# A change to a kernel

A Trainium2 kernel in raw Bass. Each change is traced through the code before it is run; then its result is given, and at the end why.

## The inputs

The reference program's inputs, by name, type and shape:

~~~text
L0_attn_x: float32 [16, 256, 128]
L0_attn_W_kv: float32 [128, 32]
L0_attn_g_kv: float32 [32]
L0_attn_W_kdec: float32 [32, 128]
L0_attn_W_vdec: float32 [32, 128]
L0_attn_W_q: float32 [128, 64]
L0_attn_W_qdec: float32 [64, 128]
L0_attn_W_krope: float32 [128, 512]
L0_attn_W_qrope: float32 [64, 512]
L0_attn_W_o: float32 [128, 128]
L0_ffn_router_w: float32 [128, 8]
L0_ffn_router_b: float32 [8]
L0_ffn_routed_w1: float32 [8, 128, 64]
L0_ffn_routed_w3: float32 [8, 128, 64]
L0_ffn_routed_w2: float32 [8, 64, 128]
L0_ffn_shared_w1: float32 [2, 128, 64]
L0_ffn_shared_w3: float32 [2, 128, 64]
L0_ffn_shared_w2: float32 [2, 64, 128]
L1_attn_Wq: float32 [128, 128]
L1_attn_Wk: float32 [128, 128]
L1_attn_Wv: float32 [128, 128]
L1_attn_Wo: float32 [128, 128]
L1_attn_rel_emb: float32 [32, 16]
L1_ffn_gate_w: float32 [8, 128]
L1_ffn_gate_b: float32 [8]
L1_ffn_w1: float32 [8, 512, 128]
L1_ffn_b1: float32 [8, 512]
L1_ffn_w2: float32 [8, 128, 512]
L1_ffn_b2: float32 [8, 128]
L2_attn_Wq: float32 [128, 256]
L2_attn_Wk: float32 [128, 256]
L2_attn_Wv: float32 [128, 256]
L2_attn_Wo: float32 [256, 128]
L2_ffn_gamma_light: float32 [128]
L2_ffn_wq_light: float32 [128, 512]
L2_ffn_wkv_light: float32 [128, 1024]
L2_ffn_wo_light: float32 [512, 128]
L2_ffn_q_routing_token: float32 [128]
L2_ffn_kv_routing_token: float32 [128]
L2_ffn_gamma_heavy: float32 [128]
L2_ffn_wq_heavy: float32 [128, 512]
L2_ffn_wkv_heavy: float32 [1024, 128]
L2_ffn_wo_heavy: float32 [512, 128]
L3_attn_Wqkv_w: float32 [3072, 128]
L3_attn_Wqkv_b: float32 [3072]
L3_attn_Wo_w: float32 [128, 1024]
L3_attn_Wo_b: float32 [128]
L3_attn_ghost: float32 [16]
L3_ffn_index_b: int32 [256]
L3_ffn_index_t: int32 [256]
L3_ffn_sw1: float32 [64, 128]
L3_ffn_sb1: float32 [64]
L3_ffn_sw2: float32 [64, 128]
L3_ffn_sb2: float32 [64]
L3_ffn_sw3: float32 [128, 64]
L3_ffn_sb3: float32 [128]
L3_ffn_s_ln_g: float32 [64]
L3_ffn_s_ln_b: float32 [64]
L3_ffn_sg_w: float32 [1, 128]
L3_ffn_sg_b: float32 [1]
L3_ffn_eg_w: float32 [8, 128]
L3_ffn_eg_b: float32 [8]
L3_ffn_exp_bias: float32 [8]
L3_ffn_ew1: float32 [8, 64, 128]
L3_ffn_eb1: float32 [8, 64]
L3_ffn_ew2: float32 [8, 64, 128]
L3_ffn_eb2: float32 [8, 64]
L3_ffn_ew3: float32 [8, 128, 64]
L3_ffn_eb3: float32 [8, 128]
L3_ffn_sel_ln_g: float32 [64]
L3_ffn_sel_ln_b: float32 [64]
~~~

## The kernel

This version passes the check below. Parts that the changes do not touch are left out, as marked.

~~~python
import math
from contextlib import ExitStack
import numpy as np
import concourse.bass as bass
from concourse import mybir
ALU = mybir.AluOpType
ACT = mybir.ActivationFunctionType
AX = mybir.AxisListType
F32 = mybir.dt.float32
U32 = mybir.dt.uint32
P = 128
BATCH, SEQ, DM = 16, 256, 128
TILES = BATCH * SEQ // P
TOK = BATCH * SEQ
BIG = 1.0e30
LN_EPS = 1e-5
CREDIT = 1
BANK = 512
W_COLS = (5760, 8864)
def rope_tables(dim, heads_rows, content, scale, through=1.0):
# ... lines 21 to 25 left out
    one = np.concatenate([np.full((content, SEQ), through, np.float32), c], 0)
    two = np.concatenate([np.zeros((content, SEQ), np.float32), s], 0)
    pad = np.zeros((P, 2, SEQ), np.float32)
    n = heads_rows * (content + dim)
# ... lines 30 to 41 stand in the diff
    dist = 255 - np.arange(383)
    n = np.maximum(dist, 0)
    large = 16 + (np.log(np.maximum(n, 1).astype(np.float32) / np.float32(16)) / np.float32(math.log(8.0))
                  * np.float32(16)).astype(np.int32)
# ... lines 46 to 54 left out
    before = np.concatenate([(c < q), (c < q + P)], 1).astype(np.float32)
    parts = [
        ("ident", np.eye(P, dtype=np.float32)),
        ("flip", np.ascontiguousarray(np.eye(P, dtype=np.float32)[::-1])),
        ("causal", np.where(c - P > q, np.float32(BIG), np.float32(0.0)).astype(np.float32)),
        ("rope40q", rope_tables(32, 3, 8, -1.0 / math.sqrt(40.0))),
        ("rope40k", rope_tables(32, 3, 8, 1.0, 0.0)),
# ... lines 62 to 68 stand in the diff
    at, out, resident, staged = 0, {}, [], {}
    for name, a in parts:
        if name in STAGED:
            staged[name] = a
            continue
# ... lines 74 to 78 left out
class Core:
# ... lines 80 to 88 left out
        self.bank = [ctx.enter_context(nc.psum_tensor(f"bank{i}", [P, BANK], F32)) for i in range(8)]
# ... lines 90 to 92 left out
    def const(self, name, rows=P):
        if name in STAGED:
            return weight(self, STAGED[name], name)[0:rows, :]
        a, n = self.at[name]
        return self.cst[0:rows, a:a + n]
def place_weights(items, region_cols):
    at, out = 0, {}
    for name, rows, cols in items:
# ... lines 101 to 126 left out
LAYOUT = {k: place_weights(v, W_COLS[k % 2]) for k, v in WEIGHTS.items()}
def weight(core, k, name):
    rows, at, cols = LAYOUT[k][name]
    return core.W[k % 2][0:rows, at:at + cols]
def load_weights(core, eng, k):
    for name, rows, cols in WEIGHTS[k]:
# ... lines 133 to 146 left out
def counter(start):
    total = [start]
# ... lines 149 to 156 left out
def normalize_stage(core, ctx, n, first=False, last=False, unit=False, next_weights=()):
    nc, X, XT = core.nc, core.X, core.XT
    G = 4
    GROUPS = TILES // G
    SQUARES = 8
    LOADS = 4 if first else 0
# ... lines 163 to 165 left out
    with ExitStack() as mem:
# ... lines 167 to 177 left out
        def _(sp):
            give_credit(sp, credited)
            if first:
                sp.dma_start(core.cst[:, :], core.dram["consts"]).then_inc(core.consts_in, 16)
                x = core.dram["x"].rearrange("(t p) d -> p t d", p=P)
                for k in range(LOADS):
                    part = slice(k * TILES // LOADS, (k + 1) * TILES // LOADS)
                    sp.dma_start(X[:, part, :], x[:, part, :]).then_inc(x_loaded[k], 16)
# ... lines 186 to 245 left out
        def _(act):
# ... lines 247 to 249 left out
            if not last:
                for g in range(BY_ACT):
                    act.wait_ge(group_turned, g + 1 + CREDIT)
                    act.activation(XT[:, g * BANK:(g + 1) * BANK], core.bank[g][:, :], ACT.Copy)
# ... lines 254 to 270 stand in the diff
    wk = n if weights_of is None else weights_of
    H, dv, dvp, hps, slots, keys, units = hd.H, hd.dv, hd.dvp, hd.hps, hd.slots, hd.keys, hd.units
    U = len(units)
    LT, LV = (3, 5) if U >= 8 else (2, 3)
    LE = LV - 1 if hd.two_banks else LV
    TAIL = LE + (6 if moments else 3)
# ... lines 277 to 281 left out
    sb = lambda s, shape, dt=F32: mem.enter_context(nc.sbuf_tensor(f"a{n}_{s}", shape, dt))
    with mem:
        mem.callback(retire, core, credited)
        S0, S1, T0, T1, O0, O1, PRE, EPI = core.bank
        sbank, tbank, obank = [S0, S1], [T0, T1], [O0, O1]
        FIRST = [PRE, EPI, O0, O1]
# ... lines 288 to 295 stand in the diff
        sm = [sb(f"sm{i}", [P, BANK]) for i in range(R)] if masked else None
        pr = [sb(f"pr{i}", [P, BANK]) for i in range(R)]
        pt = [sb(f"pt{i}", [P, BANK]) for i in range(R)]
        top = sb("top", [P, 2, H])
        den = sb("den", [P, 2, H])
# ... lines 301 to 305 left out
        B["bias"] = sb("bias", [P, H, SEQ]) if head_bias else None
        S = {}
# ... lines 308 to 312 left out
        steps.alloc(sb, sem, B, S)
# ... lines 314 to 316 left out
        if beside:
            beside.alloc(sem, S)
        S["credits"] = sem("credits")
        if head_bias:
# ... lines 321 to 327 stand in the diff
        NB = steps.kinds.index("v")
        EW = 2 if hd.two_banks else 1
        block = mem.enter_context(nc.Block())
        at_slot = [[] for _ in range(U)]
        for j in range(NS):
            at_slot[j * U // NS].append(j)
        def unit_runs(u):
# ... lines 335 to 353 stand in the diff
            if (u >= 0 and in_pair(i, s)) or (u < 0 and not (isinstance(i, int) and i == 0)):
                return [u]
            return []
        def in_pair(i, s):
            return not (isinstance(i, int) and i == BATCH // 2)
        def ending(i, s, lag):
            return [e for e in range(-4, 4) if end_of(e) == s - lag and lagging(i, s, lag)]
# ... lines 361 to 365 left out
        @block.tensor
        def _(pe):
# ... lines 368 to 388 stand in the diff
                out = S["turned_out%d" % (s % 2)]
                pe.wait_ge(out, i * U + s // 2 + CREDIT)
                for j in range(4):
                    mm = pe.transpose(tbank[s % 2][:, j * P:(j + 1) * P], pr[s % R][:, j * P:(j + 1) * P], ident)
                mm.then_inc(S["turned"], 1)
            def values(i, s):
                b, u = divmod(s % (2 * U), U)
                qt, h0, nh = units[u]
                k0, kw = keys[qt]
                pe.wait_ge(S["turned_out%d" % (s % 2)], i * U + s // 2 + 1 + CREDIT)
                if u == 0:
                    pe.wait_ge(S["step_out"], total(i, 2 * NS, (s // U + 1) * NS) + CREDIT)
                if h0 == 0:
                    e = s // U * 2 + qt
                    pe.wait_ge(S["normed"], total(i, 4, e - (0 if hd.two_banks else 1)) + CREDIT)
                nb = kw // P
                for h in range(h0, h0 + nh):
                    slot, j = divmod(h, hps)
                    ob = obank[slot // 4] if hd.two_banks else obank[qt]
                    o = ob[j * dvp:(j + 1) * dvp, (slot % 4) * P:(slot % 4 + 1) * P]
                    for kb in range(nb):
                        col = ((h - h0) * nb + kb) * P
                        mm = pe.matmul(o, B["v"][b][:, k0 // P + kb, h, :], pt[s % R][:, col:col + P],
                                       start=(kb == 0), stop=(kb == nb - 1))
                mm.then_inc(S["values"], 1)
            def epi_turn(i, e, r):
                ne = (4 * i + e) * EW + r
                if r == 0:
                    pe.wait_ge(S["repeated"], 4 * i + e + 1 + CREDIT)
                    pe.wait_ge(S["residual"], 4 * i + e + CREDIT)
                pe.wait_ge(S["rep_out"], ne + CREDIT)
                for j in range(4):
                    mm = pe.transpose(EPI[:, j * P:(j + 1) * P],
                                      rx[e % RX][:, (r * 4 + j) * hps:(r * 4 + j + 1) * hps, :].rearrange("p a b -> p (a b)"),
                                      ident)
                mm.then_inc(S["rep_turned"], 1)
            def epi_project(i, e):
                pe.wait_ge(S["normed"], 4 * i + e + 1 + CREDIT)
                wo = epilogue.wo
                for j in range(slots):
                    mm = pe.matmul(EPI[:, 0:DM], on[:, j, :], wo[:, j * DM:(j + 1) * DM],
                                   start=(j == 0), stop=(j == slots - 1))
                mm.then_inc(S["projected"], 1)
            def step(i, b, j, first=False):
                seq = 2 * i + b
                pe.wait_ge(S["step_out"], (max(j - len(FIRST) + 1, 0) if first else seq * NS + j) + CREDIT)
                if j == 0:
                    pe.wait_ge(S["x_copied"], seq + 1 + CREDIT)
# ... lines 437 to 460 stand in the diff
            dve.wait_ge(core.weights_in[wk], loaded_count(wk))
            for b in range(2):
                dve.memset(B["v"][b][:, :, :, :], 0.0).then_inc(S["v_zero"], 1)
            def mask(i, s):
                b, u = divmod(s % (2 * U), U)
                qt, h0, nh = units[u]
                k0, kw = keys[qt]
                dve.wait_ge(S["scores"], i * 2 * U + s + 1 + CREDIT)
                if masked:
                    dve.wait_ge(S["probs"], total(i, 2 * U, s - R + 1) + CREDIT)
                    carry_waits(core, dve)
                    m0 = SEQ - kw
                    for h in range(nh):
                        mk = B["bias"][:, h0 + h, m0:SEQ] if head_bias else causal[:, m0:SEQ]
                        ins = dve.tensor_tensor_reduce(
                            sm[s % R][:, h * kw:(h + 1) * kw], sbank[s % 2][:, h * kw:(h + 1) * kw], mk,
                            1.0, 3.0e38, ALU.add, ALU.min, top[:, qt, h0 + h:h0 + h + 1])
                    ins.then_inc(S["masked"], 1)
                else:
                    dve.tensor_reduce(top[:, qt, h0:h0 + nh],
                                      sbank[s % 2][:, :].rearrange("p (h k) -> p h k", k=kw), AX.X, ALU.min
                                      ).then_inc(S["masked"], 1)
            def turn_out(i, s):
                dve.wait_ge(S["turned"], i * 2 * U + s + 1 + CREDIT)
                dve.wait_ge(S["values"], total(i, 2 * U, s - R + 1) + CREDIT)
                dve.tensor_copy(pt[s % R][:, :], tbank[s % 2][:, :]).then_inc(S["turned_out0"], 1)
            def recip(i, e):
                qt = e % 2
                dve.wait_ge(S["probs"], i * 2 * U + end_of(e) + 1 + CREDIT)
                dve.wait_ge(S["repeated"], total(i, 4, e - 1) + CREDIT)
                if ghost:
                    dve.tensor_tensor(rden[:, qt, :], den[:, qt, :], weight(core, wk, ghost), ALU.add).then_inc(S["ghosted"], 1)
                    dve.wait_ge(S["ghosted"], 4 * i + e + 1 + CREDIT)
                    dve.reciprocal(rden[:, qt, :], rden[:, qt, :]).then_inc(S["recip"], 1)
                else:
                    dve.reciprocal(rden[:, qt, :], den[:, qt, :]).then_inc(S["recip"], 1)
            def norm(i, e):
                qt = e % 2
                dve.wait_ge(S["values"], i * 2 * U + end_of(e) + 1 + CREDIT)
                dve.wait_ge(S["rep_out"], (4 * i + e + 1) * EW + CREDIT)
# ... lines 501 to 529 left out
            def step(i, b, j, first=False):
                seq = 2 * i + b
                if steps.engine[j] == "dve":
                    dve.wait_ge(S["step_mm"], seq * NS + j + 1 + CREDIT)
                    if first and steps.engine[j - 1] == "act":
                        dve.wait_ge(S["step_out"], j + CREDIT)
# ... lines 536 to 542 stand in the diff
                    steps.dve(dve, core, B, S, FIRST[j % len(FIRST)] if first else PRE, j, b % 2, seq).then_inc(S["step_out"], 1)
# ... lines 544 to 554 stand in the diff
                for v in lagging(i, s, LT):
                    if v % 2 == 0:
                        turn_out(i, v)
                for e in ending(i, s, 1):
                    recip(i, e)
                if moments:
                    for e in ending(i, s, LE + 5):
                        keep_moments(i, e)
                    for e in ending(i, s, LE + 4):
                        tile_aggregate(i, e)
                    for e in ending(i, s, LE + 3):
                        tile_stats(i, e)
                for e in ending(i, s, LE + 2):
                    residual(i, e)
                for e in ending(i, s, LE + 1):
                    norm(i, e)
                if in_pair(i, s):
                    for j in at_slot[s % U][-1:]:
                        step(i, s // U + 1, j)
            slots_of_pair(dve, slot)
        @block.scalar
        def _(act):
# ... lines 577 to 579 left out
            def probs(i, s):
                b, u = divmod(s % (2 * U), U)
                qt, h0, nh = units[u]
                k0, kw = keys[qt]
                act.wait_ge(S["masked"], i * 2 * U + s + 1 + CREDIT)
                act.wait_ge(S["turned"], total(i, 2 * U, s - R + 1) + CREDIT)
                if u in (0, per_qt[0]):
                    e = s // U * 2 + qt
                    act.wait_ge(S["recip"], total(i, 4, e - 1) + CREDIT)
                src = sm[s % R] if masked else sbank[s % 2]
                for h in range(nh):
                    ins = act.activation(pr[s % R][:, h * kw:(h + 1) * kw], src[:, h * kw:(h + 1) * kw], ACT.Exp,
                                         bias=top[:, qt, h0 + h:h0 + h + 1], scale=-1.0,
                                         accum_out=den[:, qt, h0 + h:h0 + h + 1])
                ins.then_inc(S["probs"], 1)
            def turn_out(i, s):
                act.wait_ge(S["turned"], i * 2 * U + s + 1 + CREDIT)
                act.wait_ge(S["values"], total(i, 2 * U, s - R + 1) + CREDIT)
                act.activation(pt[s % R][:, :], tbank[s % 2][:, :], ACT.Copy).then_inc(S["turned_out1"], 1)
            def rep_out(i, e, r):
                act.wait_ge(S["rep_turned"], (4 * i + e) * EW + r + 1 + CREDIT)
                if r == 0:
                    act.wait_ge(S["normed"], 4 * i + e + CREDIT)
                act.activation(rt[:, 4 * r:4 * r + 4, :].rearrange("p a b -> p (a b)"), EPI[:, :],
                               ACT.Copy).then_inc(S["rep_out"], 1)
            def step(i, b, j, first=False):
# ... lines 606 to 617 stand in the diff
                        beside.act(act, S, i, s)
                if in_pair(i, s):
                    for j in at_slot[s % U][:-1]:
                        step(i, s // U + 1, j)
                for v in lagging(i, s, LT):
                    if v % 2 == 1:
                        turn_out(i, v)
                for r in range(EW):
                    for e in ending(i, s, LE - (EW - 1 - r)):
                        rep_out(i, e, r)
                if in_pair(i, s):
                    for j in at_slot[s % U][-1:]:
                        step(i, s // U + 1, j)
            slots_of_pair(act, slot)
        @block.gpsimd
        def _(pool):
            def copy_x(i, b):
                seq = 2 * i + b
                pool.wait_ge(S["step_mm"], total(i, 2 * NS, (b - 1) * NS) + CREDIT)
                carry_waits(core, pool)
                steps.copy_x(pool, core, B, S, b % 2, seq)
                pool.tensor_copy(B["xs"][b % 2][:, :], XT[:, bass.ds(seq * SEQ, SEQ)]).then_inc(S["x_copied"], 1)
# ... lines 640 to 646 stand in the diff
                    r = steps.rank(j)
                    rows = hd.rows(c0)
                    pool.wait_ge(S["step_out"], seq * NS + j + 1 + CREDIT)
                    dst = (B["q"][b % 2] if kind == "q" else B["k"])[0:rows, c0, :]
                    if kind == "k":
                        pool.wait_ge(S["k_spread"], seq * NK + CREDIT)
                    tt = B["tt"][j % 2]
                    pool.tensor_tensor(dst, tt[0:rows, 0, :], tt[0:rows, 1, :], ALU.add).then_inc(S["rope_added"], 1)
                if kind == "k":
                    if steps.roped:
                        pool.wait_ge(S["rope_added"], seq * NR + r + 1 + CREDIT)
# ... lines 658 to 668 stand in the diff
                pool.wait_ge(S["rep_turned"], total(i, 4 * EW, (e - RX + 1) * EW) + CREDIT)
                carry_waits(core, pool)
                pool.tensor_copy(rx[e % RX][:, :, :], rden[:, e % 2, :].unsqueeze(2).to_broadcast([P, H, dvp])
# ... lines 672 to 677 left out
            def slot(i, s):
                for e in ending(i, s, 1):
                    repeat(i, e)
                if in_pair(i, s):
                    b, u = divmod(s, U)
                    for j in at_slot[u]:
# ... lines 684 to 690 stand in the diff
    return ap.rearrange("p t d -> p (t d)")
class Steps:
    roped = False
# ... lines 694 to 707 left out
class RotarySteps(Steps):
    roped = True
    def __init__(self, stage):
        self.kinds = ["q", "k", "v"]
        self.engine = ["dve"] * 3
# ... lines 713 to 716 left out
        if self.kinds[j] in "qk":
# ... lines 718 to 723 left out
    def dve(self, dve, core, B, S, PRE, j, b, seq):
        if self.kinds[j] in "qk":
            table = core.const("rope8" + self.kinds[j])
            return dve.tensor_tensor(B["tt"][j % 2][:, :, :].rearrange("p a b -> p (a b)"), PRE[:, :], table, ALU.mult)
        return value_out(dve, B, PRE, b, 8, 16)
# ... lines 729 to 733 left out
    def dve(self, dve, core, B, S, i, e, xt, y):
        dve.tensor_tensor(xt, y, xt, ALU.add).then_inc(S["residual"], 1)
def bias_setup_stage(core, ctx, bias):
# ... lines 737 to 742 left out
    with ExitStack() as mem:
        mem.callback(retire, core, credited)
        rows = mem.enter_context(nc.sbuf_tensor("bias_rows_sb", [16, 383], F32))
# ... lines 746 to 763 left out
        def _(sp):
            give_credit(sp, credited)
            sp.wait_ge(rows_out, 1 + CREDIT)
            sp.dma_start(scratch, rows[:, :]).then_inc(rows_stored, 16)
            sp.wait_ge(rows_stored, 16 + CREDIT)
            window = bass.AP(scratch.tensor, 0, [[1, P], [383, 16], [1, SEQ]])
            sp.dma_start(bias, window).then_inc(bias_in, 16)
# ... lines 771 to 776 left out
def l1_attention(core, ctx, next_weights=()):
    hd = Heads(16, 8, 8, [(0, P), (0, SEQ)], causal=True)
    attention_stage(core, ctx, 2, hd, RotarySteps(2), Epilogue(weight(core, 2, "l1_wo")),
                    next_weights=next_weights, head_bias=True)
class PlainSteps(Steps):
# ... lines 782 to 786 left out
        self.kinds = ["q"] * n + ["k"] * n + ["v"] * nv
        self.engine = ["act"] * n + ["act"] * n + ["dve"] * nv
# ... lines 789 to 797 left out
    def pe(self, pe, core, B, S, PRE, j, b, seq):
        kind = self.kinds[j]
        w = weight(core, self.stage, self.names["qkv".index(kind)])
        if kind in "qk":
# ... lines 802 to 813 left out
        t, part = divmod(r, per)
        return pe.matmul(PRE[:, :], B["xs"][b][:, t * P:(t + 1) * P], w[:, part * BANK:(part + 1) * BANK],
                         start=True, stop=True)
# ... lines 817 to 823 stand in the diff
        act.wait_ge(S["bias_scaled"], 1 + CREDIT)
        for c in range(c0, c1):
            bias = B["nbq"][:, c:c + 1] if q else weight(core, self.stage, self.biases[1])[:, c:c + 1]
            ins = act.activation(dst[:, c, :], PRE[:, (c - c0) * SEQ:(c - c0 + 1) * SEQ], ACT.Identity,
                                 bias=bias, scale=self.scale if q else 1.0)
        return ins
    def dve(self, dve, core, B, S, PRE, j, b, seq):
        H = self.vwidth // self.dv
        if self.nv == 1:
            return value_out(dve, B, PRE, b, self.dv, H)
        r = j - self.kinds.index("v")
        per = self.nv // 2
        t, part = divmod(r, per)
        h0, h1 = part * BANK // self.dv, (part + 1) * BANK // self.dv
        dst = B["v"][b][:, t, h0:h1, :].rearrange("p h d -> p (h d)")
        if self.biases:
            bv = weight(core, self.stage, self.biases[2])[:, part * BANK:(part + 1) * BANK]
            return dve.tensor_tensor(dst, PRE[:, :], bv, ALU.add)
        if self.value_scale is not None:
            return dve.tensor_scalar(dst, PRE[:, :], self.value_scale[:, bass.ds(seq, 1), t], None, ALU.mult)
        return dve.tensor_copy(dst, PRE[:, :])
def l2_attention(core, ctx, next_weights=()):
    hd = Heads(16, 16, 16, [(0, P), (0, SEQ)], causal=True)
    steps = PlainSteps(4, ("l2_wq", "l2_wk", "l2_wv"), 256, 256, 16, -1.0 / math.sqrt(8.0))
# ... lines 848 to 853 left out
    def dve(self, dve, core, B, S, i, e, xt, y):
        dve.tensor_tensor(B["yb"][:, :], y, self.bo, ALU.add).then_inc(S["epilogue"], 1)
        dve.wait_ge(S["epilogue"], 4 * i + e + 1 + CREDIT)
        dve.tensor_tensor(xt, B["yb"][:, :], xt, ALU.add).then_inc(S["residual"], 1)
def l3_attention(core, ctx, next_weights=()):
    hd = Heads(16, 64, 64, [(0, P), (0, SEQ)], causal=True)
    steps = PlainSteps(6, ("l3_wq", "l3_wk", "l3_wv"), 1024, 1024, 64, -1.0 / 8.0, biases=("l3_bq", "l3_bk", "l3_bv"))
    attention_stage(core, ctx, 6, hd, steps, BiasedEpilogue(weight(core, 6, "l3_wo"), weight(core, 6, "l3_bo")),
                    next_weights=next_weights, ghost="l3_ghost")
class LatentSteps(Steps):
    roped = True
    def __init__(self, rkv, F):
        self.kinds = ["pre"] + ["q"] * 6 + ["k"] * 6 + ["v"]
        self.engine = ["dve"] * 14
# ... lines 868 to 875 left out
    def before(self, dve, core, B, S):
        for b in range(2):
            dve.tensor_copy(B["table"][b][:, SEQ:], core.const("rope40k")[:, SEQ:]).then_inc(S["sines"], 1)
# ... lines 879 to 882 left out
    def pe(self, pe, core, B, S, PRE, j, b, seq):
        kind = self.kinds[j]
# ... lines 885 to 900 left out
    def dve(self, dve, core, B, S, PRE, j, b, seq):
        kind = self.kinds[j]
        if kind == "pre":
            return dve.tensor_tensor(B["table"][b][:, 0:SEQ], PRE[:, 0:SEQ], core.const("rope40k")[:, 0:SEQ], ALU.add)
        if kind == "v":
            for t in range(2):
                ins = dve.tensor_scalar(B["v"][b][:, t, :, 0:8], PRE[:, t * P:(t + 1) * P].rearrange("p (h d) -> p h d", d=8),
                                        self.rkv[:, bass.ds(seq * 2 + t, 1)], None, ALU.mult)
            return ins
        c = self.chunks_of[j][0]
        m = min(640, (c + 1) * 120) - c * 120
        if kind == "k":
            dve.wait_ge(S["sines"], 2 + CREDIT)
            dve.wait_ge(S["step_out"], seq * self.count + 1 + CREDIT)
        table = B["table"][b][0:m, :] if kind == "k" else core.const("rope40q", m)
        return dve.tensor_tensor(B["tt"][j % 2][0:m, :, :].rearrange("p a b -> p (a b)"), PRE[0:m, :], table, ALU.mult)
def fold_stage(core, ctx, F):
    nc, bank = core.nc, core.bank
# ... lines 919 to 951 left out
def latent_stage(core, ctx, KV, rkv):
# ... lines 953 to 957 left out
    with ExitStack() as mem:
# ... lines 959 to 987 left out
        def _(dve):
            with dve.Fori(0, BATCH // 2) as i:
                for b in range(2):
                    s = 2 * i + b
                    dve.wait_ge(kv_mm, s + 1 + CREDIT)
                    dst = KV[:, bass.ds(2 * s, 2), :]
# ... lines 994 to 1007 left out
def l0_attention(core, ctx, next_weights=()):
    with ExitStack() as mem:
        KV = mem.enter_context(core.nc.sbuf_tensor("KV", [P, TILES + 4, 32], F32))
# ... lines 1011 to 1015 left out
        hd = Heads(16, 40, 8, [(0, P), (0, SEQ)], causal=True)
# ... lines 1017 to 1020 left out
def gate_stage(core, ctx, n, w, m, dve_part, act_part, outs, setup=None):
# ... lines 1022 to 1028 left out
    with ExitStack() as mem:
        mem.callback(retire, core, credited)
        LT = mem.enter_context(nc.sbuf_tensor(f"g{n}_LT", [m, TOK], F32))
        sb = lambda s, shape, dt=F32: mem.enter_context(nc.sbuf_tensor(f"g{n}_{s}", shape, dt))
        B = {"logits": core.bank[0][:, 0:TILES * m].rearrange("p (t e) -> p t e", e=m), "sb": sb}
# ... lines 1034 to 1121 left out
        dve.tensor_tensor(B["one"][:, :, :], over(iota, SH, 1), over(B["idxf"][:, :, 0], SH, 2), ALU.is_equal).then_inc(dve_done, 1)
# ... lines 1123 to 1132 left out
        dve.tensor_tensor(B["one"][:, :, :], B["one"][:, :, :], over(B["p1"][:, :], SH, 2), ALU.mult).then_inc(dve_done, 1)
# ... lines 1134 to 1136 left out
        dve.tensor_tensor(gates[:, :, :], B["one"][:, :, :], B["two"][:, :, :], ALU.add).then_inc(ready, 1)
# ... lines 1138 to 1141 left out
def l0_ffn(core, ctx, next_weights=()):
# ... lines 1143 to 1145 left out
    with ExitStack() as mem:
        mem.callback(retire, core, credited)
        sb = lambda s, shape, dt=F32: mem.enter_context(nc.sbuf_tensor(f"f0_{s}", shape, dt))
# ... lines 1149 to 1153 left out
        spread = [sb(f"spread{i}", [P, 4, BANK]) for i in range(2)]
        gate_rows = nc.dram_tensor("gate_rows", (8, TOK), F32, kind="Internal").ap()
        rows_stored, gates_in = sem("rows_stored"), [sem(f"gates_in{i}") for i in range(2)]
        B = {"stat": sb("stat", [P, 4, 6]), "mv": sb("mv", [P, 4, 2])}
# ... lines 1158 to 1162 left out
        bank = core.bank
# ... lines 1164 to 1215 left out
        def _(dve):
            with dve.Fori(0, 4) as i:
                for g in range(2):
                    for p in range(PAIRS):
# ... lines 1220 to 1222 left out
                        dst = prod[u % 2][:, :] if p < 4 else hid[g][:, p, :]
# ... lines 1224 to 1279 left out
SORTED = 40
def l1_places(core, ctx, win, gate, R, x_sorted):
    nc, bank = core.nc, core.bank
# ... lines 1283 to 1286 left out
    FILLS = 4
    with ExitStack() as mem:
        mem.callback(retire, core, credited)
        sb = lambda s, shape, dt=F32: mem.enter_context(nc.sbuf_tensor(f"p1_{s}", shape, dt))
        tot, before = sb("tot", SH), [sb(f"before{i}", SH) for i in range(2)]
        n, full, tiles, part, start, shift = (sb("n", [P, 8]), sb("full", [P, 8, TILES]), sb("tiles", [P, 8]),
                                              sb("part", [P, 8, 8]), sb("start", [P, 8]), sb("shift", [P, 8]))
        past, expert, place = sb("past", [P, SORTED, 8]), sb("expertf", [P, SORTED]), sb("placef", [P, TILES])
        pos = sb("pos", SH)
        rows = x_sorted.shape[0] // FILLS
# ... lines 1297 to 1364 left out
            dve.tensor_copy(R["place"][:, :], place[:, :])
def l1_ffn(core, ctx, next_weights=()):
# ... lines 1367 to 1370 left out
    x_sorted = nc.dram_tensor("x_sorted", (ROWS, DM), F32, kind="Internal").ap()
    y_sorted = nc.dram_tensor("y_sorted", (SORTED * P, DM), F32, kind="Internal").ap()
# ... lines 1373 to 1456 left out
                def turn(i, t):
                    pe.wait_ge(h_out, 8 * i + t + 1 + CREDIT)
                    pe.wait_ge(hidden, 8 * i + max(t - 1, 0) + CREDIT)
                    for c in range(4):
                        mm = pe.transpose(TB[t % 2][:, c * P:(c + 1) * P], h[t % 2][:, c * P:(c + 1) * P], ident)
                    mm.then_inc(h_turned, 1)
# ... lines 1463 to 1533 left out
SELT = NSEL // P
# ... lines 1535 to 1541 left out
        sb = lambda s, shape, dt=F32: mem.enter_context(nc.sbuf_tensor(f"sel_{s}", shape, dt))
# ... lines 1543 to 1569 left out
def l3_ffn(core, ctx, next_weights=()):
# ... lines 1571 to 1575 left out
    ident, bank = core.const("ident"), core.bank
    with ExitStack() as outer:
        osb = lambda s, shape, dt=F32: outer.enter_context(nc.sbuf_tensor(f"f3_{s}", shape, dt))
        M = {"jcol": osb("jcol", [P, SELT]), "jrow": osb("jrow", [P, NSEL])}
        U = osb("U", [P, NZ, HF])
# ... lines 1581 to 1809 left out
        with ExitStack() as mem:
# ... lines 1811 to 1815 left out
            place = [sb(f"place{i}", [P, SELT, BANK]) for i in range(2)]
# ... lines 1817 to 1829 left out
            def _(pool):
                with pool.Fori(0, GR // 2) as i:
                    for g in range(2):
                        G = 2 * i + g
# ... lines 1834 to 1841 left out
            def _(pe):
                with pe.Fori(0, GR // 2) as i:
                    for g in range(2):
                        G = 2 * i + g
# ... lines 1846 to 1851 left out
                    for g in range(2):
                        G = 2 * i + g
# ... lines 1854 to 1868 left out
            def _(act):
                with act.Fori(0, GR // 2) as i:
                    for g in range(2):
                        G = 2 * i + g
# ... lines 1873 to 1876 left out
            def _(dve):
                def place_set(i, g):
                    G = 2 * i + g
# ... lines 1880 to 1885 left out
                with dve.Fori(0, GR // 2) as i:
                    place_set(i, 0)
                    place_set(i, 1)
                    for g in range(2):
                        G = 2 * i + g
# ... lines 1891 to 1908 left out
class Descent:
    PER_PAIR = 7
    def __init__(self, core, mem):
        sb = lambda s, cols: mem.enter_context(core.nc.sbuf_tensor(f"d_{s}", [2 * BATCH, cols], F32))
        self.s, self.t, self.junk = sb("s", SEQ), sb("t", SEQ), sb("junk", SEQ)
        self.smax, self.na, self.nm, self.S, self.L = [sb(n, 1) for n in ("smax", "na", "nm", "S", "L")]
# ... lines 1915 to 1921 left out
    def has(self, i, s):
        return not isinstance(i, int) and s < self.PER_PAIR
    def dve(self, dve, S, i, s):
        m = self.PER_PAIR * i - self.PER_PAIR + s
        dve.wait_ge(S["logged"], m + CREDIT)
        dve.tensor_scalar(self.na[:, :], self.L[:, :], self.nm[:, :], self.logk, ALU.subtract, ALU.subtract
                          ).then_inc(S["na_ready"], 1)
        dve.wait_ge(S["na_ready"], m + 1 + CREDIT)
        dve.tensor_scalar(self.nm[:, :], self.smax[:, :], self.na[:, :], -1.0, ALU.min, ALU.mult
                          ).then_inc(S["low_ready"], 1)
        dve.tensor_scalar(self.t[:, :], self.s[:, :], self.na[:, :], None, ALU.min).then_inc(S["shifted"], 1)
# ... lines 1933 to 1983 left out
def routing_finish(core, ctx, D, VS, SQ):
# ... lines 1985 to 1988 left out
    with ExitStack() as mem:
        mem.callback(retire, core, credited)
        sb = lambda s, shape, dt=F32: mem.enter_context(nc.sbuf_tensor(f"r_{s}", shape, dt))
        sc, u, sel = [sb(n, [R, SEQ]) for n in ("sc", "u", "sel")]
        ones = sb("ones", [R, P])
        row = [sb(f"row{i}", [R, SEQ]) for i in range(2)]
# ... lines 1995 to 1997 left out
        (na_ready, scored, exped, selected, turned, turned_out,
         spread, row_ready, owned, tied, counted, ranked, picked, scaled, credits) = [sem(n) for n in (
             "na_ready", "scored", "exped", "selected",
             "turned", "turned_out", "spread", "row_ready", "owned", "tied", "counted", "ranked", "picked", "scaled", "credits")]
        before, ident = core.const("before"), core.const("ident")
        bank = core.bank
# ... lines 2004 to 2008 left out
        def _(pe):
# ... lines 2010 to 2014 left out
            with pe.Fori(0, BATCH // 2) as i:
                for b in range(2):
# ... lines 2017 to 2019 left out
                    pe.matmul(bank[2 + b][:, 0:SEQ], ones[:, :], row[b][:, :], start=True, stop=True
                              ).then_inc(spread, 1)
        @block.gpsimd
        def _(pool):
            pool.wait_ge(exped, 1 + CREDIT)
            with pool.Fori(0, BATCH // 2) as i:
                for b in range(2):
                    pool.wait_ge(spread, 2 * i + CREDIT)
# ... lines 2028 to 2031 left out
        def _(act):
            act.wait_ge(scored, 1 + CREDIT)
            act.activation(sc[:, :], D.t[:, :], ACT.Exp).then_inc(exped, 1)
        @block.vector
        def _(dve):
# ... lines 2037 to 2039 left out
            dve.tensor_scalar(D.na[:, :], D.L[:, :], D.nm[:, :], D.logk, ALU.subtract, ALU.subtract).then_inc(na_ready, 1)
            dve.wait_ge(na_ready, 1 + CREDIT)
            dve.tensor_scalar(D.t[:, :], D.s[:, :], D.na[:, :], 0.0, ALU.subtract, ALU.min).then_inc(scored, 1)
# ... lines 2043 to 2050 left out
            with dve.Fori(0, BATCH // 2) as i:
                dve.wait_ge(ranked, 2 * i + CREDIT)
                for b in range(2):
                    dve.wait_ge(spread, 2 * i + b + 1 + CREDIT)
# ... lines 2055 to 2086 left out
    def dve(self, dve, core, B, S, i, e, xt, y):
        t = 4 * i + e
        dve.tensor_scalar(B["yb"][:, :], y, self.factors[:, bass.ds(t, 1)], None, ALU.mult).then_inc(S["epilogue"], 1)
        dve.wait_ge(S["epilogue"], t + 1 + CREDIT)
        dve.tensor_tensor(xt, B["yb"][:, :], xt, ALU.add).then_inc(S["residual"], 1)
def l2_ffn(core, ctx, next_weights=()):
    with ExitStack() as mem:
        VS = mem.enter_context(core.nc.sbuf_tensor("VS", [P, BATCH + 1, 2], F32))
        SQ = mem.enter_context(core.nc.sbuf_tensor("SQ", [P, TILES], F32))
        D = Descent(core, mem)
# ... lines 2097 to 2108 left out
        core = Core(nc, ctx, dram)
        normalize_stage(core, ctx, 0, first=True, next_weights=(0, 1))
        l0_attention(core, ctx)
        normalize_stage(core, ctx, 1, next_weights=(2,))
        l0_ffn(core, ctx)
        normalize_stage(core, ctx, 2, next_weights=(3,))
        l1_attention(core, ctx)
        normalize_stage(core, ctx, 3, next_weights=(4,))
        l1_ffn(core, ctx)
        normalize_stage(core, ctx, 4, next_weights=(5,))
        l2_attention(core, ctx)
        normalize_stage(core, ctx, 5, next_weights=(6,))
        l2_ffn(core, ctx)
        normalize_stage(core, ctx, 6, next_weights=(7,))
# ... lines 2123 to 2125 left out
        normalize_stage(core, ctx, 8, last=True)
def spaced(a, H, dv, dvp):
    n = a.shape[1]
    out = np.zeros((H, dvp, n), np.float32)
    out[:, :dv] = a.reshape(H, dv, n)
# ... lines 2131 to 2136 stand in the diff
    o = {}
    head_cat = lambda c, r: np.concatenate([c.reshape(-1, 16, 8), r.reshape(-1, 16, 32)], 2).reshape(-1, 640)
    zero = lambda rows, d: np.zeros((rows, 16 * d), np.float32)
    o["l0_wkv"], o["l0_wkvT"], o["l0_wqT"] = v["L0_attn_W_kv"], v["L0_attn_W_kv"].T, v["L0_attn_W_q"].T
# ... lines 2141 to 2166 left out
    o["l1_multiples"] = np.arange(0, TOK, P, dtype=np.float32).reshape(1, 32)
    o["l1_iota"] = np.arange(SORTED, dtype=np.float32).reshape(1, SORTED)
    for k in "qkv":
        o[f"l2_w{k}"] = v[f"L2_attn_W{k}"]
# ... lines 2171 to 2193 stand in the diff
    o["l3_s1"] = np.concatenate([v["L3_ffn_sw1"].T, v["L3_ffn_sw2"].T], 1)
    o["l3_sb"] = row("L3_ffn_sb1", "L3_ffn_sb2")
    o["l3_s3"], o["l3_sb3"] = v["L3_ffn_sw3"].T, row("L3_ffn_sb3")
# ... lines 2197 to 2230 left out
~~~

## The check

Each version is built for the chip and then run in the instruction-level simulator with its race detector on. The run must end, and the outputs must be finite and agree with the reference within bounds. A version can fail by a data race, a semaphore race, a deadlock, NaN or inf, wrong values, a read of memory that it has not written, or a refusal by the build. The simulator fills memory that was never written with NaN and refuses most reads of bytes that still belong to an earlier tile.

## Change 1, to the kernel above

~~~diff
--- before.py
+++ after.py
@@ -30,12 +30,12 @@
     pad[:n, 0] = np.tile(one, (heads_rows, 1)) * np.float32(scale)
     pad[:n, 1] = np.tile(two, (heads_rows, 1)) * np.float32(scale)
     return pad.reshape(P, 2 * SEQ)
-def head_rows(D):
-    hpc = P // D
-    m = np.zeros((P, hpc), np.float32)
-    for h in range(hpc):
-        m[h * D:(h + 1) * D, h] = 1.0
-    return m
+def head_rows(D, tile_rows):
+    n = tile_rows // D
+    m = np.zeros((P // tile_rows, tile_rows, n), np.float32)
+    for h in range(n):
+        m[:, h * D:(h + 1) * D, h] = 1.0
+    return m.reshape(P, n)
 def shape_constants():
     q = np.arange(P)[:, None]
     c = np.arange(2 * P)[None, :]
@@ -62,7 +62,7 @@
         ("content40", np.tile(np.pad(np.tile(np.arange(40) < 8, 3), (0, P - 120)).astype(np.float32), (P, 1))),
         ("rope8q", rope_tables(8, 16, 0, -1.0 / math.sqrt(8.0))),
         ("rope8k", rope_tables(8, 16, 0, 1.0)),
-        ("heads40", head_rows(40)), ("heads8", head_rows(8)), ("heads16", head_rows(16)), ("heads64", head_rows(64)),
+        ("heads40", head_rows(40, P)), ("heads8", head_rows(8, 32)), ("heads16", head_rows(16, 64)),
         ("bucket", onehot), ("future", neg), ("logk", logk), ("before", before),
         ("iota8", np.tile(np.arange(8, dtype=np.float32), (P, 1))),
     ]
@@ -254,17 +254,31 @@
 class Heads:
     def __init__(self, H, D, dv, keys, causal=False):
         self.H, self.D, self.dv, self.causal = H, D, dv, causal
-        self.hpc = P // D
+        self.tile_rows = 32 if D <= 8 else 64 if D <= 16 or D == 64 else P
+        self.hpt = self.tile_rows // D
+        self.tiles = P // self.tile_rows
+        self.hpc = self.tiles * self.hpt
         self.chunks = -(-H // self.hpc)
         self.dvp = 32 if dv <= 32 else 64
         self.hps = P // self.dvp
         self.slots = H // self.hps
         self.keys = keys
-        self.units = [(qt, h, BANK // keys[qt][1]) for qt in range(2)
-                      for h in range(0, H, BANK // keys[qt][1])]
+        self.units = []
+        for qt in range(2):
+            nh = BANK // keys[qt][1]
+            firsts = list(range(0, H, nh))
+            if self.tiles > 1 and nh == 2:
+                firsts = [8 * g + f for g in range(H // 8) for f in (0, 4, 2, 6)]
+            self.units += [(qt, h, nh) for h in firsts]
         self.two_banks = self.slots > 4
     def rows(self, c):
         return min(self.hpc, self.H - c * self.hpc) * self.D
+    def place(self, h):
+        if self.hpt == 1:
+            return h // 8 * 4 + h % 4, h % 8 // 4 * self.tile_rows, self.tile_rows, 0
+        c, k = divmod(h, self.hpc)
+        t, i = divmod(k, self.hpt)
+        return c, t * self.tile_rows, self.rows(c) if self.tiles == 1 else self.tile_rows, i
 def attention_stage(core, ctx, n, hd, steps, epilogue, moments=True,
                     next_weights=(), head_bias=False, ghost=None, weights_of=None, beside=None):
     nc, X, XT = core.nc, core.X, core.XT
@@ -288,8 +302,9 @@
         B = {}
         B["xs"] = [sb(f"xs{i}", [P, SEQ]) for i in range(2)]
         B["q"] = [sb(f"q{i}", [P, hd.chunks, SEQ]) for i in range(2)]
-        B["k"] = sb("k", [P, hd.chunks, SEQ])
-        B["kx"] = [sb(f"kx{i}", [P, H, SEQ]) for i in range(2)]
+        spread = hd.hpt > 1
+        B["k"] = sb("k", [P, hd.chunks, SEQ]) if spread else None
+        B["kx"] = [sb(f"kx{i}", [P, min(H, hd.chunks * hd.hpt), SEQ]) for i in range(2)]
         B["v"] = [sb(f"v{i}", [P, 2, H, dvp]) for i in range(2)]
         masked = hd.causal
         R = 4
@@ -321,7 +336,7 @@
             bias_setup_stage(core, ctx, B["bias"][:, :, :])
         ident = core.const("ident")
         causal = core.const("causal")
-        hmask = core.const(f"heads{hd.D}")
+        hmask = core.const(f"heads{hd.D}") if spread else None
         NS = steps.count
         NK = steps.kinds.count("k")
         NR = NK + steps.kinds.count("q")
@@ -335,19 +350,19 @@
             qt, h0, nh = units[u]
             h = h0
             while h < h0 + nh:
-                c = h // hd.hpc
-                m = min(h0 + nh, (c + 1) * hd.hpc) - h
-                yield h, m, c
+                i = hd.place(h)[3]
+                m = min(h0 + nh - h, hd.hpt - i)
+                yield h, m
                 h += m
         def end_of(e):
             return (e // 2) * U + last_of[e % 2]
         def slots_of_pair(eng, slot):
-            for s in range(2 * U):
+            for s in range(0, 2 * U, 2):
                 slot(0, s)
             with eng.Fori(1, BATCH // 2) as i:
-                for s in range(2 * U):
+                for s in range(0, 2 * U, 2):
                     slot(i, s)
-            for s in range(TAIL):
+            for s in range(0, TAIL, 2):
                 slot(BATCH // 2, s)
         def lagging(i, s, lag):
             u = s - lag
@@ -368,21 +383,28 @@
             pe.wait_ge(core.weights_in[wk], loaded_count(wk))
             def scores(i, s):
                 b, u = divmod(s % (2 * U), U)
-                qt, h0, nh = units[u]
-                k0, kw = keys[qt]
                 read = S["masked"] if masked else S["probs"]
-                pe.wait_ge(read, total(i, 2 * U, s - 1) + CREDIT)
+                pe.wait_ge(read, total(i, 2 * U, s) + CREDIT)
                 if u == 0:
-                    pe.wait_ge(S["k_spread"], (2 * i + b + 1) * NK + CREDIT)
+                    if spread:
+                        pe.wait_ge(S["k_spread"], (2 * i + b + 1) * NK + CREDIT)
                     pe.wait_ge(S["step_out"], (2 * i + b) * NS + NB + CREDIT)
                     if steps.roped:
                         pe.wait_ge(S["rope_added"], (2 * i + b + 1) * NR + CREDIT)
-                for h, m, c in unit_runs(u):
-                    rows = hd.rows(c)
-                    mm = pe.matmul(sbank[s % 2][:, (h - h0) * kw:(h - h0 + m) * kw],
-                                   B["q"][b][0:rows, c, qt * P:(qt + 1) * P],
-                                   B["kx"][b][0:rows, h:h + m, k0:k0 + kw], start=True, stop=True)
-                mm.then_inc(S["scores"], 1)
+                runs = [list(unit_runs(u + j)) for j in range(2)]
+                for n in range(max(len(r) for r in runs)):
+                    for j in range(2):
+                        if n >= len(runs[j]):
+                            continue
+                        qt, h0, nh = units[u + j]
+                        k0, kw = keys[qt]
+                        h, m = runs[j][n]
+                        c, r0, rows, x = hd.place(h)
+                        mm = pe.matmul(sbank[j][:, (h - h0) * kw:(h - h0 + m) * kw],
+                                       B["q"][b][r0:r0 + rows, c, qt * P:(qt + 1) * P],
+                                       B["kx"][b][r0:r0 + rows, c * hd.hpt + x:c * hd.hpt + x + m, k0:k0 + kw], start=True, stop=True)
+                        if n == len(runs[j]) - 1:
+                            mm.then_inc(S["scores"], 1)
             def turn(i, s):
                 b, u = divmod(s % (2 * U), U)
                 pe.wait_ge(S["probs"], i * 2 * U + s + 1 + CREDIT)
@@ -437,24 +459,30 @@
                 steps.pe(pe, core, B, S, FIRST[j % len(FIRST)] if first else PRE, j, b % 2, seq).then_inc(S["step_mm"], 1)
             for j in range(NS):
                 step(0, 0, j, True)
-            def slot(i, s):
-                if in_pair(i, s):
-                    scores(i, s)
-                for v in lagging(i, s, LT):
-                    turn(i, v)
-                if in_pair(i, s):
-                    for j in at_slot[s % U][:-1]:
-                        step(i, s // U + 1, j)
-                for v in lagging(i, s, LV):
-                    values(i, v)
-                for e in ending(i, s, LE + 2):
-                    epi_project(i, e)
-                for r in range(EW):
-                    for e in ending(i, s, LE - (EW - 1 - r)):
-                        epi_turn(i, e, r)
-                if in_pair(i, s):
-                    for j in at_slot[s % U][-1:]:
-                        step(i, s // U + 1, j)
+            def slot(i, first):
+                both = (first, first + 1)
+                if in_pair(i, first):
+                    scores(i, first)
+                for s in both:
+                    for v in lagging(i, s, LT):
+                        turn(i, v)
+                for s in both:
+                    if in_pair(i, s):
+                        for j in at_slot[s % U][:-1]:
+                            step(i, s // U + 1, j)
+                for s in both:
+                    for v in lagging(i, s, LV):
+                        values(i, v)
+                for s in both:
+                    for e in ending(i, s, LE + 2):
+                        epi_project(i, e)
+                    for r in range(EW):
+                        for e in ending(i, s, LE - (EW - 1 - r)):
+                            epi_turn(i, e, r)
+                for s in both:
+                    if in_pair(i, s):
+                        for j in at_slot[s % U][-1:]:
+                            step(i, s // U + 1, j)
             slots_of_pair(pe, slot)
         @block.vector
         def _(dve):
@@ -536,7 +564,7 @@
                     if steps.kinds[j] == "v":
                         dve.wait_ge(S["v_zero"], 2 + CREDIT)
                         dve.wait_ge(S["values"], total(i, 2 * U, (b - 1) * U) + CREDIT)
-                    if steps.kinds[j] == "k" and not steps.roped:
+                    if spread and steps.kinds[j] == "k" and not steps.roped:
                         dve.wait_ge(S["k_spread"], seq * NK + CREDIT)
                     if steps.roped and steps.kinds[j] in "qk":
                         dve.wait_ge(S["rope_added"], seq * NR + max(steps.rank(j) - 1, 0) + CREDIT)
@@ -544,11 +572,15 @@
             steps.before(dve, core, B, S)
             for j in range(NS):
                 step(0, 0, j, True)
-            def slot(i, s):
-                if in_pair(i, s):
-                    mask(i, s)
-                    if beside and beside.has(i, s):
-                        beside.dve(dve, S, i, s)
+            def slot(i, first):
+                for s in (first, first + 1):
+                    if in_pair(i, s):
+                        mask(i, s)
+                        if beside and beside.has(i, s):
+                            beside.dve(dve, S, i, s)
+                for s in (first, first + 1):
+                    rest(i, s)
+            def rest(i, s):
                 if in_pair(i, s):
                     for j in at_slot[s % U][:-1]:
                         step(i, s // U + 1, j)
@@ -606,12 +638,15 @@
                 seq = 2 * i + b
                 if steps.engine[j] == "act":
                     act.wait_ge(S["step_mm"], seq * NS + j + 1 + CREDIT)
-                    if steps.kinds[j] == "k":
+                    if spread and steps.kinds[j] == "k":
                         act.wait_ge(S["k_spread"], seq * NK + CREDIT)
                     steps.act(act, core, B, S, FIRST[j % len(FIRST)] if first else PRE, j, b % 2, seq).then_inc(S["step_out"], 1)
             for j in range(NS):
                 step(0, 0, j, True)
-            def slot(i, s):
+            def slot(i, first):
+                for s in (first, first + 1):
+                    one(i, s)
+            def one(i, s):
                 if in_pair(i, s):
                     probs(i, s)
                     if beside and beside.has(i, s):
@@ -640,7 +675,7 @@
             def step(i, b, j):
                 seq = 2 * i + b
                 kind = steps.kinds[j]
-                if kind not in "qk":
+                if kind not in "qk" or not spread:
                     return
                 c0, c1 = steps.chunks_of[j]
                 if steps.roped:
@@ -658,11 +693,12 @@
                     else:
                         pool.wait_ge(S["step_out"], seq * NS + j + 1 + CREDIT)
                     for c in range(c0, c1):
-                        a, z, rows = c * hd.hpc, min(H, (c + 1) * hd.hpc), hd.rows(c)
+                        rows = hd.rows(c)
+                        n = min(hd.hpt, H - c * hd.hpc)
                         ins = pool.tensor_tensor(
-                            B["kx"][b % 2][0:rows, a:z, :],
-                            B["k"][0:rows, c:c + 1, :].to_broadcast([rows, z - a, SEQ]),
-                            hmask[0:rows, 0:z - a].unsqueeze(2).to_broadcast([rows, z - a, SEQ]), ALU.mult)
+                            B["kx"][b % 2][0:rows, c * hd.hpt:c * hd.hpt + n, :],
+                            B["k"][0:rows, c:c + 1, :].to_broadcast([rows, n, SEQ]),
+                            hmask[0:rows, 0:n].unsqueeze(2).to_broadcast([rows, n, SEQ]), ALU.mult)
                     ins.then_inc(S["k_spread"], 1)
             def repeat(i, e):
                 pool.wait_ge(S["recip"], 4 * i + e + 1 + CREDIT)
@@ -684,7 +720,10 @@
                         step(i, b + 1, j)
                     if u == U // 2:
                         copy_x(i, b + 2)
-            slots_of_pair(pool, slot)
+            def pair(i, first):
+                for s in (first, first + 1):
+                    slot(i, s)
+            slots_of_pair(pool, pair)
 def total(i, each, k):
     return max(i * each + k, 0) if isinstance(i, int) else i * each + k
 def joined(ap):
@@ -817,7 +856,7 @@
     def act(self, act, core, B, S, PRE, j, b, seq):
         c0, c1 = self.chunks_of[j]
         q = self.kinds[j] == "q"
-        dst = B["q"][b] if q else B["k"]
+        dst = B["q"][b] if q else B["kx"][b] if B["k"] is None else B["k"]
         if not self.biases:
             return act.activation(dst[:, c0:c1, :].rearrange("p c t -> p (c t)"), PRE[:, :], ACT.Copy,
                                   scale=self.scale if q else 1.0)
@@ -2131,6 +2170,9 @@
     return out.reshape(-1, P, n).transpose(1, 0, 2).reshape(P, -1)
 def half_swapped(a, H, d):
     return a.reshape(a.shape[0], H, 2, d // 2)[:, :, ::-1].reshape(a.shape)
+def paired(a):
+    n = a.shape[1]
+    return a.reshape(a.shape[0], n // 512, 2, 4, 64).transpose(0, 1, 3, 2, 4).reshape(a.shape[0], n)
 def chunked(a):
     return a.reshape(-1, P, a.shape[1]).transpose(1, 0, 2).reshape(P, -1)
 def lay_out(v):
@@ -2171,23 +2213,23 @@
     o["l2_wo"] = spaced(v["L2_attn_Wo"], 16, 16, 32)
     for s, kind in (("l", "light"), ("h", "heavy")):
         o[f"l2_g{s}"] = v[f"L2_ffn_gamma_{kind}"].reshape(P, 1)
-        o[f"l2_wq{s}"] = v[f"L2_ffn_wq_{kind}"]
+        o[f"l2_wq{s}"] = paired(v[f"L2_ffn_wq_{kind}"])
         wkv = v[f"L2_ffn_wkv_{kind}"]
         if s == "l":
             k, w = wkv[:, 0:512], wkv[:, 512:1024]
         else:
             w = wkv.T.reshape(P, 8, 2, 64)
             k, w = w[:, :, 0].reshape(P, 512), w[:, :, 1].reshape(P, 512)
-        o[f"l2_wk{s}"], o[f"l2_wv{s}"] = k, w
+        o[f"l2_wk{s}"], o[f"l2_wv{s}"] = paired(k), w
         o[f"l2_wo{s}"] = chunked(v[f"L2_ffn_wo_{kind}"])
     tok = np.zeros((P, 64), np.float32)
     tok[:, 15], tok[:, 31] = v["L2_ffn_q_routing_token"], v["L2_ffn_kv_routing_token"]
     o["l2_tok"] = tok
     w, bias = v["L3_attn_Wqkv_w"].T, v["L3_attn_Wqkv_b"]
     for j, k in enumerate("qkv"):
-        o[f"l3_w{k}"] = w[:, j * 1024:(j + 1) * 1024]
-        b = bias[j * 1024:(j + 1) * 1024]
-        o[f"l3_b{k}"] = b.reshape(1, 1024) if k == "v" else b.reshape(8, P).T
+        part, b = w[:, j * 1024:(j + 1) * 1024], bias[j * 1024:(j + 1) * 1024].reshape(1, 1024)
+        o[f"l3_w{k}"] = part if k == "v" else paired(part)
+        o[f"l3_b{k}"] = b if k == "v" else paired(b).reshape(8, P).T
     o["l3_wo"] = chunked(v["L3_attn_Wo_w"].T)
     o["l3_bo"], o["l3_ghost"] = v["L3_attn_Wo_b"].reshape(1, P), v["L3_attn_ghost"].reshape(1, 16)
     row = lambda *names: np.concatenate([v[s].reshape(-1) for s in names]).reshape(1, -1)
~~~

### Trace

1. Hunks in diff order.
- `head_rows`: takes `tile_rows`; columns per tile, not per chunk. `heads64` leaves the constants.
- `Heads`: `tile_rows`, `hpt`, `tiles`, a new unit order, and `place`.
- Buffers: `kx` is now sized `min(H, chunks*hpt)`; `B["k"]` and `hmask` vanish where `hpt` is 1.
- `unit_runs` follows row tiles; `slots_of_pair` steps by 2.
- `scores` fills both score banks, waiting `total(i, 2*U, s)`.
- PE, DVE, ACT and Pool slots now cover two units.
- `k_spread` waits are gated by `spread`; Pool spreads `n` columns.
- `PlainSteps.act` writes `kx[b]` directly where `k` is None.
- `paired` permutes the wq, wk and bias columns of the 64-wide heads.

2. Mask constants. `head_rows(8, 32)` is (4,32,4) reshaped to [128,4], ones at row 32t+8i+r, column i. `head_rows(16, 64)` is [128,4]; `head_rows(40, P)` is (1,128,3), as before. Whether an unseen line still names `heads64` or states mask widths cannot be read; `STAGED` is left out.

3. Geometry. D=8: 32 rows, hpt 4, tiles 4, hpc 16, chunks 1. D=16: 64, 4, 2, 8, 2. D=40: 128, 3, 1, 3, 6. D=64 with H=16: 64, 1, 2, 2, 8. With H=16, `kx` is 4, 8, 16 and 8 blocks. For D=40, head 15 gives c=5, x=0, index 15, the last block. Do Pool's writes cover it? c=5: `n = min(3, 16-15)` = 1, block 15. Covered.

4. Do q and k meet at the right head? D=8, h=6: t=1, i=2, rows 32..63, kx column 2, whose mask keeps rows 48..55; head 6 lives in rows 48..55. D=64, h=5: c=1, r0=64. `paired` places (g,t,j) at (g,j,t), so chunk 1 holds head 1 then head 5. The bias gets the same permutation and `reshape(8, P).T`. Values stay unpermuted and `values` still uses h.

5. Row tiles and banks. Matmuls from different row tiles may overlap, and the Trainium skill's tensor tiling and PSUM pages make a shared bank between row tiles a collision. Units for H=16: qt0 starts 0,4,8,12; qt1 starts 0,4,2,6,8,12,10,14. D=64, unit 0: heads 0-3, all r0=0, bank 0; unit 4: heads 4-7, r0=64, bank 1. qt1 pair (2,6): tiles 0 and 1. D=16: h%8<4 is tile 0, the same split. D=8: (8,12) are tiles 2 and 3, one run each. No bank sees two row tiles within a pair. Bases 0/32/64/96 with 32 rows and 0/64 with 64 rows are legal. D=40 keeps base 0; its runs are 3+1 and 2+2 heads, and 3*128 columns fit.

6. Bank reuse. `pe.wait_ge(read, total(i, 2 * U, s) + CREDIT)` at s=2 needs reads of units 0 and 1, hence both banks free. `read` is `probs` where unmasked, so ACT's reads are covered. Each unit increments `scores` on its last run. With interleaved runs, might unit u+1 increment before u? Run counts are equal in each pair (2/2 for D=40 qt0, 4/4 for four-head units at D=64). For D=40 qt1, (0,1) is one run, (2,3) has i=2, hence two; the pair is (0,4,...) only if `tiles > 1`, so here it is units 0 and 2: 1 run against 2. Unit 0 ends first, in order. The pair h0=4,6: (4,5) one run, (6,7) one. Pair 8,10: (8) i=2 gives two runs, (10,11) i=1 gives one. There unit j=1 ends at n=0, while unit j=0 ends at n=1.

7. Follow that pair. Order: n=0 j=0, n=0 j=1 (increments), n=1 j=0 (increments). `mask(i, s)` waits `scores >= s+1`. After the first increment the count is s+1, credited to unit s+1, while unit s still lacks its n=1 matmul, head 9. The unit's `nh` is 2 and DVE reads `sbank[s % 2]` columns for both heads. Nothing orders that read after the head 9 matmul. The earlier code put one increment per unit after all of its runs, so the count named the unit; here it does not.

8. Recheck the run split. h=8: `divmod(8, 3)` = (2, 2), so m = min(2, 3-2) = 1, then h=9 (c=3, i=0), m=1: two runs. h=10: (3, 1), m = min(2, 2) = 2: one run. `tiles` is 1 for D=40, so `firsts` stays range(0,16,2), and units 8 and 9 start at 8 and 10: one pair. `l0_attention` builds `Heads(16, 40, 8, ...)`, causal. The count at first=8, i=0: 8 before, 9 after unit 9's matmul, 10 after head 9's. `mask(0, 8)` waits 9 plus credit, so DVE can start on bank S0 columns 0:512 while PE writes columns 256:512 of S0. Does another DVE wait close it? `probs` waits concern units up to 4, and `carry_waits` (body left out) is called only with `core` and the engine. None shown names the second run. PE in-order completion does not help, since the awaited matmul is the earlier one. Apart from the credit, all increments come from PE in order, so they do not race one another.

9. PE step order. PE runs `[:-1]` of both slots, then the last of both. Latent has NS=14, U=12: slots 0:[0,1], 1:[2], 6:[7,8], 7:[9]. Order 0,1,2 and 7,8,9 holds. A 12-step stage has one per slot. No inversion.

10. Pair lags. LT=3, LV=5: `values` of s-5 and s-4 need turns out from slots s-2 and s-1, the previous pair. Two banks: `values(4)` in pair 8 waits `normed` of e=0, DVE's `norm` in `rest(8)`, which needs `values(3)`, issued just before. `norm` precedes DVE's last step. No cycle shows.

11. Direct `kx[b]` writes (D=64). ACT's write follows `step_mm`, whose matmul PE issues after all scores of the sequence two back; matmuls finish in order. Readers wait `step_out >= seq*NS + NB`. `k_spread` has no incrementer there, and its printed PE, DVE and ACT waits are gated by `spread`.

12. Weighing. Geometry, permutation, row tiles and lags hold. The fault is in the first attention stage, unit pair (8, 10) of the 40-wide heads, every sequence: `scores` reaches unit 8's threshold one matmul early, so DVE reads PSUM bank S0 while PE may still write it. It is an unordered access on the same bytes and a bank conflict. The forecast is a data race, ahead of any wrong value it might cause.

Verdict before the run: it fails with a data race (chance of passing: 5 in 100).

### Result

The version failed with a data race.

~~~text
PsumBankConflict: PSUM bank conflict (core 0): DVE READ(bank0) and the earlier PE WRITE(bank0) both use PSUM bank 0, partitions 0-31, and nothing orders them: the earlier instruction is PE instruction #165 and engine DVE is only synchronized with PE instructions through #164.
Prior Instruction I-580 :  PE Matmult out=[dt.float32@bank0_set+256:[[512, 128], [1, 256]]] in=[dt.float32@a0_kx0_set+2304:[[4096, 120], [1, 256]], dt.float32@a0_q0_set+896:[[1536, 120], [1, 128]]] start_tensor_calc=True stop_tensor_calc=True tile_size=(128, 128) tile_position=(0, 0)  update:S[a0_scores]++1
Current Instruction I-1779 : DVE TENSOR_TENSOR_REDUCE_ADD_MIN out=[dt.float32@a0_sm0_set:[[512, 128], [1, 256]], dt.float32@a0_top_set+24:[[32, 128], [1, 1]]] in=[dt.float32@bank0_set:[[512, 128], [1, 256]], dt.float32@cst_set+256:[[532, 128], [1, 256]], 300000000000000000000000000000000000000, 1] isa_opcode=174 verify=True op_name=TENSOR_TENSOR_REDUCE_ADD_MIN rd1_en=True subdim=0 shape=CustomDveShape.TTSS imm2=0.0 row=1 perf_max=0 stateful=False 
~~~

## Trying a fix

Step 7 found it. PE #165 (I-580) is head 9's matmul: `kx0` offset 2304 is block 9, bank0 +256. DVE I-1779, head 8 (`top` +24), is synchronized only through #164, unit 9's early increment. The repair tried here makes `scores` increments follow unit order.

~~~diff
--- before.py
+++ after.py
@@ -393,7 +393,7 @@
                         pe.wait_ge(S["rope_added"], (2 * i + b + 1) * NR + CREDIT)
                 runs = [list(unit_runs(u + j)) for j in range(2)]
-                for n in range(max(len(r) for r in runs)):
+                for n in range(-max(len(r) for r in runs), 0):
                     for j in range(2):
-                        if n >= len(runs[j]):
+                        if n + len(runs[j]) < 0:
                             continue
                         qt, h0, nh = units[u + j]
@@ -404,5 +404,5 @@
                                        B["q"][b][r0:r0 + rows, c, qt * P:(qt + 1) * P],
                                        B["kx"][b][r0:r0 + rows, c * hd.hpt + x:c * hd.hpt + x + m, k0:k0 + kw], start=True, stop=True)
-                        if n == len(runs[j]) - 1:
+                        if n == -1:
                             mm.then_inc(S["scores"], 1)
             def turn(i, s):
~~~

Runs are now aligned at their ends: for pair (8, 10) the order is head 8, head 9 with its increment, then heads 10 and 11 with theirs. Equal run counts keep their old order, and each unit still increments once. The remaining risk is a second fault in a later stage, above all the direct `kx` writes and row tiles of the 64-wide heads, which the failed run never reached. A pass is likelier than not. Chance of passing: 83 in 100.

The patched version passed the check.

The patched version passed, which confirms that `scores` increments in unit order suffice; it was not run on a chip. The patch cures the fault. Pairs with equal run counts keep their alternation, so no row-tile interleaving is given up. The only pairs whose order moves are qt1 pairs of the 40-wide heads, which use one row tile. No other printed place shows the slip; the pass tests no hunk alone.

## Why change 1 failed

A count names a unit only if the increments arrive in unit order. Before the change `scores` issued all the runs of one unit, then its one increment, so the count kept that promise.

The rule on the bank comes from the message and the Trainium skill's PSUM page: a TensorE write and a VectorE access to one bank and quadrant at the same time collide even at disjoint columns. A chip could raise the collision error and return wrong reads.

The trace in hindsight. Steps 6 to 8 decided it, by the run counts 2 against 1.

Labels were wrong. Step 12's "unit pair (8, 10)" gives first heads; the units are 8 and 9. Step 6's "units 0 and 2" are units 4 and 5, and step 5's "unit 4" is unit 1. Step 6's "Run counts are equal in each pair" is false for qt1 of the 40-wide heads, as its own later counts show, and step 5's list of runs leaves out the 1+3 of unit 2 (heads 8 to 11). Step 5's order of qt1 starts holds only where `tiles > 1`; the 40-wide heads also have H=16 and keep 0, 2, 4 and so on, as step 8 has it. Step 12's "on the same bytes" holds only for the later head 9 read; in the reported pair DVE reads columns 0-255 and PE writes 256-511.

The body of `carry_waits` was left out; the failing run settles that no other wait orders this pair. Step 2's doubt over `heads64` and `STAGED` is settled by the patched version, which passed.

To carry over. When matmul runs of two units are interleaved under one counting semaphore and the waits tell the units apart by its count, list the run counts of every pair and check that the lower unit's last run is issued before the upper unit's last run. With the runs aligned at their starts, as in change 1, a lower unit with more runs than its partner lets the partner's increment satisfy the wait; the reverse split (1 against 2, units 4 and 5) is harmless.
